# A change to a kernel

A Trainium2 kernel in raw Bass. Each change is traced through the code before it is run; then its result is given, and at the end why.

## The kernel

This version passes the check below. Parts that the changes do not touch are left out, as marked.

~~~python
from contextlib import ExitStack
import concourse.bass as bass
from concourse import mybir
F32 = mybir.dt.float32
BF16 = mybir.dt.bfloat16
I32 = mybir.dt.int32
ALU = mybir.AluOpType
AX_X = mybir.AxisListType.X
ACT = mybir.ActivationFunctionType
P = 128
B, S, D = 16, 112, 256
K = 375
# ... lines 13 to 18 left out
GS = G * S
E, SE, H = 8, 2, 512
HM = H // P
NH, HD = 16, 16
# ... lines 23 to 25 left out
DONE = tuple((2 * (i + 1) * GS + E * (P - 1)) // P for i in range(NG))
NTILE = DONE[-1]
SEG = NG * E
NV = 10
# ... lines 30 to 43 left out
def first_layer(nc, ctx, stages, then, dram, x_res, xh_moe, weight1, weight2, slots, expert_row, row_base, weights, mhalf, ps, bank, ident, ones, tiles_ready, scattered, new_semaphore, pool_semaphore, block):
    def sb(name, shape, dt=F32):
        return ctx.enter_context(nc.sbuf_tensor(name, shape, dt))
    def sem(name):
        return new_semaphore(name)
    rw1, rw2, rw3 = weights
    (ctxT, ctxn, mask_i, drop, keep, sc, scm, probs, pT, uT, qT, xhT, xh), (wk1, wv1, cT, ka, kr, va), (sw1, sw2, sw3, gluT) = stages
    add = drop
# ... lines 52 to 82 left out
    before = sb("before", [S, S])
# ... lines 84 to 94 left out
    index = sb("index", [S, G])
# ... lines 96 to 119 left out
    behind, within = (started[:].rearrange("p t e -> p (t e)")[:, k * B * NTILE:(k + 1) * B * NTILE].rearrange("p (b t) -> p b t", b=B) for k in range(2))
# ... lines 121 to 123 left out
    s = {n: sem(n) for n in (
# ... lines 125 to 132 left out
    s.update({n: pool_semaphore(n) for n in ("mask_in0", "mask_in1")})
# ... lines 134 to 144 left out
    def _(sp):
# ... lines 146 to 156 left out
        def keyed(b):
            sp.wait_ge(s["k3_ready"], b + 1)
            sp.dma_start(dram["kscr"][b].rearrange("s p x -> p s x"), ka[:, b % 2, :, :, :].rearrange("p s c k -> p s (c k)")).then_inc(s[f"k_out{b % 2}"], 16)
            if b < NV:
                sp.wait_ge(s["v_ready"], b + 1)
                sp.dma_start(dram["vscr"][b], va[:, b % 2, :, :, :].rearrange("p c h d -> p (c h d)")).then_inc(s[f"v_out{b % 2}"], 16)
# ... lines 163 to 178 left out
        for dst, name in ((g0_b, "g0"), (beta_b, "beta0")):
            sp.dma_start(dst[:], dram[name].rearrange("(o n) -> o n", o=1).to_broadcast([S, D])).then_inc(s["small_in"], 16)
# ... lines 181 to 183 left out
        sp.dma_start(sb3_b[:], dram["sb3"].rearrange("(o e) n -> o e n", o=1).to_broadcast([S, SE, D])).then_inc(s["small_in"], 16)
# ... lines 185 to 191 left out
        for dst, name in ((before, "before"), (iota, "iota"), (lower, "lower"), (steps, "steps"), (tiles, "tiles"), (region, "region"), (partition, "partition")):
            sp.dma_start(dst[:], dram[name]).then_inc(s["route_in"], 16)
        sp.wait_ge(s["zeros_ready"], 1)
        sp.dma_start(dram["xg"][E * REGION:ROWS, :].rearrange("(t p) d -> p t d", p=P),
                     zeros[:].unsqueeze(1).to_broadcast([P, E, D])).then_inc(s["idle_rows"], 16)
# ... lines 197 to 216 left out
        for q in range(2):
            sp.wait_ge(s[f"k_out{q}"], 16 * (B // 2))
            sp.wait_ge(s[f"v_out{q}"], 16 * (NV // 2))
# ... lines 220 to 224 left out
    def _(pool):
        n = Count()
        def load_mask(b):
            pool.dma_start(mask_i[:, b % 2, :], dram["mask"][b].to_broadcast([S, K])).then_inc(s[f"mask_in{b % 2}"], 16)
# ... lines 229 to 245 left out
        def add_bias(i):
            pool.wait_ge(s["sb3_ready"], 2)
            pool.wait_ge(s["xh1_ready"], (i + 1) * G)
            pool.tensor_tensor(x_res[:, i * G:(i + 1) * G, :], x_res[:, i * G:(i + 1) * G, :],
                               sb3_b[:, 0, :].unsqueeze(1).to_broadcast([S, G, D]), ALU.add).then_inc(s["sb3_added"], 1)
# ... lines 251 to 258 left out
        pool.memset(va[:], 1.0).then_inc(s["va_ready"], 1)
# ... lines 260 to 264 left out
        def scatter(i, batches=range(G)):
            pool.wait_ge(s["slots_ready"], i + 1)
            for b in (i * G + j for j in batches):
                for k in range(2):
                    pool.indirect_dma_start(out=dram["xg"], out_offset=bass.IndirectOffsetOnAxis(ap=places[0:S, k, b:b + 1], axis=0),
                                            in_=xh_moe[:, b, :], in_offset=None).then_inc(scattered, 16)
# ... lines 271 to 293 left out
        for e in range(E):
            if e % 2 == 0:
                pool.wait_ge(s["p12_ps"], (NG - 1) * U + G + e // 2 + 1)
            pool.indirect_dma_start(out=dram["xg"], out_offset=bass.IndirectOffsetOnAxis(ap=pads[:, e:e + 1], axis=0),
                                    in_=zeros[:], in_offset=None).then_inc(scattered, 16)
# ... lines 299 to 301 left out
    def _(v):
        V, done = nc.vector, s["dve"]
# ... lines 304 to 331 left out
        def scores(b):
            j = b % G
            v.wait_ge(s["s_ps"], b + 1)
            v.wait_ge(s["keep_ready"], b + 1)
            if b >= 2:
                v.wait_ge(s["p_ready"], b - 1)
            V.scalar_tensor_tensor(sc[:, b % 2, :], bank[4 + b % 2][0:S, 0:K], cq[:, j:j + 1], keep[:, j, :],
                                   ALU.add, ALU.mult).then_inc(s["s_read"], 1)
            v.wait_ge(s["s_read"], b + 1)
            V.tensor_tensor_reduce(out=scm[:, b % 2, :], in0=sc[:, b % 2, :], in1=add[:, j, :], scale=1.0,
                                   scalar=-3e38, op0=ALU.add, op1=ALU.max, accum_out=mx[:, j:j + 1]).then_inc(done, 1)
            v.wait_ge(done, n())
            V.tensor_scalar(nmx[:, j:j + 1], mx[:, j:j + 1], -1.0, None, ALU.mult).then_inc(s["max_ready"], 1)
# ... lines 345 to 366 left out
        def scaled(i, at):
            v.wait_ge(s["rstd_ready"], NORMS["a", i] + 1)
            for j in range(G):
                v.wait_ge(done, at - (G - 1 - j))
                V.scalar_tensor_tensor(o_sb[:, j, :], o_sb[:, j, :], rstd[:, j:j + 1], beta_b[:], ALU.mult, ALU.add).then_inc(done, 1)
                n()
        def added(i, at):
            for j in range(G):
                v.wait_ge(done, at - (G - 1 - j))
# ... lines 376 to 393 left out
        def keys(b):
# ... lines 395 to 397 left out
            V.tensor_tensor(kr[:], ps[:, 2:4, 0:KP], ka[:, b % 2, 0, :, :], ALU.subtract).then_inc(s["k_read"], 1)
# ... lines 399 to 421 left out
        def chosen(i, weight, one):
# ... lines 423 to 432 left out
            V.tensor_reduce(index[:], cand[:], axis=AX_X, op=ALU.min).then_inc(done, 1)
            v.wait_ge(done, n())
            V.tensor_tensor(one, over_tokens(iota[:]), wide(index[:]), ALU.is_equal).then_inc(done, 1)
# ... lines 436 to 469 left out
        def tiles_counted():
            V.memset(upto[:, 0, :], 0.0).then_inc(done, 1)
            v.wait_ge(done, n())
            V.tensor_tensor(over[:], counts[:].rearrange("p g e -> p (g e)").unsqueeze(2).to_broadcast([S, SEG, NT_E]),
                            steps[:].unsqueeze(1).to_broadcast([S, SEG, NT_E]), ALU.is_gt).then_inc(done, 1)
# ... lines 475 to 481 left out
            V.tensor_tensor(prod[:], lower[:].unsqueeze(1).to_broadcast([S, NG, E, E]),
                            ntile[:].unsqueeze(2).to_broadcast([S, NG, E, E]), ALU.mult).then_inc(done, 1)
# ... lines 484 to 486 left out
            V.tensor_tensor(first[:, 0:SEG].rearrange("p (g e) -> p g e", e=E), before_e[:],
                            before_g[:, 0:NG].unsqueeze(2).to_broadcast([S, NG, E]), ALU.add).then_inc(done, 1)
# ... lines 489 to 491 left out
        def segments_begun():
            v.wait_ge(done, n.now())
            V.tensor_tensor(started[:], tiles[:].unsqueeze(2).to_broadcast([S, NTILE, SEG]),
                            first[:, 1:].unsqueeze(1).to_broadcast([S, NTILE, SEG]), ALU.is_ge).then_inc(done, 1)
# ... lines 496 to 498 left out
        def experts_of_tiles():
# ... lines 500 to 510 left out
            V.tensor_copy(expert_row[:], expert_f[0:1, :]).then_inc(tiles_ready, 1)
            V.tensor_tensor(jump[:], at_first[:, 1:], at_first[:, 0:SEG], ALU.subtract).then_inc(done, 1)
            n()
        def rows_of_tiles():
            v.wait_ge(done, n.now())
            V.tensor_tensor(started[:], started[:], jump[:].unsqueeze(1).to_broadcast([S, NTILE, SEG]), ALU.mult).then_inc(done, 1)
# ... lines 517 to 519 left out
        def moves_of_tiles():
# ... lines 521 to 523 left out
            V.tensor_copy(row_base[:], base_f[0:1, :]).then_inc(tiles_ready, 1)
            V.scalar_tensor_tensor(shift[:], tiles[:], float(P), base_f[:], ALU.mult, ALU.subtract).then_inc(done, 1)
            n()
        def tiles_behind(k):
            v.wait_ge(done, n.now())
            V.tensor_tensor(behind, slot_f[:, k, :].unsqueeze(2).to_broadcast([S, B, NTILE]),
                            base_f[:].unsqueeze(1).to_broadcast([S, B, NTILE]), ALU.subtract).then_inc(done, 1)
# ... lines 531 to 534 left out
        def slots_of_outputs(k):
            v.wait_ge(done, n.now())
            V.scalar_tensor_tensor(within, behind, 0.0, within, ALU.is_ge, ALU.mult).then_inc(done, 1)
# ... lines 538 to 581 left out
        at = n.now()
        scaled(0, at)
        at = n.now()
# ... lines 585 to 587 left out
        for i in range(1, NG):
# ... lines 589 to 624 left out
            at = n.now()
            glu(i - 1, 6)
            scaled(i, at)
            at = n.now()
# ... lines 629 to 680 left out
    def _(a):
# ... lines 682 to 687 left out
        def turned_over(what, i, dst):
            for c in range(C):
                a.wait_ge(s["T_ps"], TURNS[what, i] * C + (c + 1))
                A(dst[:, c, :], bank[6 + c][:, 0:GS], ACT.Copy).then_inc(s["T_ready"], 1)
        def queries(i):
            for m in range(C):
                a.wait_ge(s["q_ps"], i * C + (m + 1))
                A(qT[:, m, :], bank[4 + m][:, 0:GS], ACT.Identity, bias=bqk[:, m:m + 1]).then_inc(s["q_ready"], 1)
        def gates_in_rows(i):
            a.wait_ge(s["lr_ps"], i + 1)
            A(lg_row[:], bank[6][0:E, 0:GS], ACT.Identity, bias=gb[:, 0:1]).then_inc(s["lr_ready"], 1)
# ... lines 699 to 707 left out
        def silus(i, m):
# ... lines 709 to 711 left out
            A(silu[:, m % 2, :], bank[up_in(i, m)[0]][:, 0:GS], ACT.Silu, bias=sb12[:, 0, m:m + 1]).then_inc(s["silu_ready"], 1)
        def keys(b):
# ... lines 714 to 716 left out
            A(ka[:, b % 2, 0, :, :], ps[:, 2:4, 0:KP], ACT.Copy).then_inc(s["k1_ready"], 1)
        def values(b):
# ... lines 719 to 723 left out
            A(va[0:KC, b % 2, 2, :, 0:HD], bank[hi][0:KC, 0:D].rearrange("p (h d) -> p h d", d=HD), ACT.Copy).then_inc(s["v_ready"], 1)
# ... lines 725 to 731 left out
        a.wait_ge(s["va_ready"], 1)
# ... lines 733 to 800 left out
    def _(t):
        mm = nc.tensor.matmul
# ... lines 803 to 826 left out
        def scores(b):
            i, j = divmod(b, G)
            t.wait_ge(s[f"ctx_in{j}"], (i + 1) * 48)
            if b >= 2:
                t.wait_ge(s["s_read"], b - 1)
            for c in range(C):
                last = mm(bank[4 + b % 2][0:S, 0:K], qT[:, c, j * S:(j + 1) * S], ctxT[:, j, c, 0:K], start=c == 0, stop=c == C - 1)
            last.then_inc(s["s_ps"], 1)
# ... lines 835 to 869 left out
        def up(i, m):
            if m == 0:
                t.wait_ge(s["shared_in"], 48)
                t.wait_ge(s["sh_read"], i * G)
                if i == 0:
                    t.wait_ge(s["v_ready"], G)
# ... lines 876 to 894 left out
        def keys(b):
            t.wait_ge(s[f"cT_in{b % 3}"], (b // 3 + 1) * 16)
            t.wait_ge(s["k_read"], b)
            if b > G:
                t.wait_ge(s["v_ready"], min(b, NV))
# ... lines 900 to 903 left out
        def values(b):
            if b < G:
                t.wait_ge(s["v_ready"], b)
# ... lines 907 to 913 left out
        def positions(i):
# ... lines 915 to 917 left out
            mm(bank[6][:, GE:2 * GE], ones[0:S, :], row, start=True, stop=True).then_inc(s["pos_ps"], 1)
# ... lines 919 to 937 left out
        mm(bank[5][0:S, 0:D], ones[0:1, 0:S], bo_row[:], start=False, stop=True).then_inc(s["fold_ps"], 1)
# ... lines 939 to 1049 left out
        t.wait_ge(s["v_ready"], NV)
# ... lines 1051 to 1054 left out
def routed_experts(nc, tensors, dram, expert_row, row_base, weights, weights_in, ps, bank, ident, always, tiles_ready, scattered, new_semaphore, pool_semaphore):
    def sem(name):
        return new_semaphore(name)
    rw1, rw2, rw3 = weights
    h1, h2, rows, rowsT, rb12, rb3, y, w12 = tensors
# ... lines 1060 to 1071 stand in the diff
            if n >= 2:
                sp.wait_ge(s["rT_ps"], n - 1)
            sp.dma_start(rows[:, q, :], xg[bass.ds(at, P), :]).then_inc(s[f"rows_in{q}"], 16)
            e = sp.value_load(expert_row[0:1, n:n + 1], min_val=0, max_val=E - 1)
# ... lines 1076 to 1096 stand in the diff
        def by_block(at):
            return at.rearrange("p (m t) -> p m t", m=HM)
        def bias(q, k):
            return rb12[:, q, k * HM:(k + 1) * HM].unsqueeze(2).to_broadcast([P, HM, P])
        def front(n):
# ... lines 1102 to 1108 left out
            V.tensor_tensor(by_block(h2[:, q, :]), by_block(bank[2 + 2 * q]), bias(q, 1), ALU.add).then_inc(s["h2_ready"], 1)
            v.wait_ge(s["silu_ready"], n + 1)
            v.wait_ge(s["h2_ready"], n + 1)
            V.tensor_tensor(h2[:, q, :], h1[:, q, :], h2[:, q, :], ALU.mult).then_inc(s["glu_ready"], 1)
        def back(n):
            q = n % 2
            if n >= 2:
# ... lines 1116 to 1122 stand in the diff
                front(n + 1)
            back(n)
            beside(n + 1)
    def scalar(a, beside):
        A = nc.scalar.activation
# ... lines 1128 to 1133 left out
        def expert_of(n):
            return a.value_load(expert_row[0:1, n:n + 1], min_val=0, max_val=E - 1)
# ... lines 1136 to 1139 left out
        a.wait_ge(tiles_ready, 1)
# ... lines 1141 to 1150 left out
        for n in range(LAST):
# ... lines 1152 to 1156 left out
            if n + 2 < NTILE:
                weights_out(n + 2, e, 1)
            beside(a, n + 1)
    def tensor(t, beside):
        mm = nc.tensor.matmul
# ... lines 1162 to 1169 left out
        def expert_of(n):
            return t.value_load(expert_row[0:1, n:n + 1], min_val=0, max_val=E - 1)
        def up(n):
            q = n % 2
            t.wait_ge(s["rT_ready"], n + 1)
            for k, (ready, sign) in enumerate((("w1_ready", "p1_ps"), ("w2_ready", "p2_ps"))):
                t.wait_ge(s[ready], n + 1)
                for m in range(HM):
                    block = slice(m * P, (m + 1) * P)
                    for c in range(C):
                        last = mm(bank[1 + 2 * q + k][:, block], w12[:, k, c, block], rowsT[:, q, c * P:(c + 1) * P], start=c == 0, stop=c == C - 1)
                last.then_inc(s[sign], 1)
# ... lines 1182 to 1191 stand in the diff
        rows_T(1)
        e = expert_of(0)
        up(0)
        for n in range(1, NTILE):
            ahead = expert_of(n)
            if n + 1 < NTILE:
# ... lines 1198 to 1203 left out
        down(LAST, e)
    return {"sync": sync, "gpsimd": gpsimd, "vector": vector, "scalar": scalar, "tensor": tensor}, s
def second_layer(nc, tensors, first, routed, dram, out, x_res, weight1, weight2, slots, mhalf, ps, bank, ident, new_semaphore, pool_semaphore):
    DEPTH = 3 * 2 * HD
    QUAD = 4
    yscr, kscr, vscr, qscr = (dram[n] for n in ("yscr", "kscr", "vscr", "qscr"))
    ((cT_1, cT_2, kst_1, vt, qst_1, kst_2, kst_3, va, pT, outT, heads, xhL, mxh, mr, mparts, mT, rec),
     (wq1, wo1, wf, vrT, cfT, bf_b, identb, stat, mv, rstd, yg, xh, xhT, qa, qr, kst_0, qst_0, wv1, cT_0)) = tensors
    kst, qst, cT = (kst_0, kst_1, kst_2, kst_3), (qst_0, qst_1), (cT_1, cT_0, cT_2)
    s = {n: new_semaphore("d_" + n) for n in (
        "weights_in", "wf_ps", "wf_ready", "identb_ready", "below_ready", "scaled", "added", "mixed", "xh_ready",
        "q_ps", "q1_ready", "q2_ready", "q3_ready", "q_out", "qs_in0", "qs_in1",
        "k_in0", "k_in1", "k_in2", "k_in3", "v_in0", "v_in1", "s_ps", "s_max", "m_ready", "mT_ps", "mT_ready", "clear", "ones_ready",
        "mrow_in0", "mrow_in1", "st_ps", "p_ready", "pv_ps", "outT_ready", "out_ps", "heads_ready", "o_ps", "x3_ready", "bf_added",
        "f_ps", "fl_ps", "bl_added", "res_ready", "res_out")}
    s.update({n: pool_semaphore("d_" + n) for n in ("y_in0", "y_in1", "y_in2", "y_in3")})
    s.update({n: first[n] for n in ("mv_ready", "rstd_ready", "T_ps", "T_ready", "dve", "pool", "cT_in0", "cT_in1", "cT_in2", "wv1_in",
# ... lines 1221 to 1226 left out
    EARLY = NG - 1
# ... lines 1228 to 1231 left out
    AHEAD, LAST = slice(0, G - 1), slice(G - 1, G)
# ... lines 1233 to 1240 left out
    PAIR = {("score", b, g): g % 2 for b in range(2) for g in range(8)}
    PAIR.update({use: n % 2 for n, use in enumerate(pair_uses())})
# ... lines 1243 to 1246 left out
    PAIR.update({("out", B - 2): 1, ("over", "f", NG - 2): 0, ("over", "o", NG - 1): 1, ("product", "o", NG - 1): 0,
                 ("product", "f", NG - 2): 1, ("product", "f", NG - 1): 0})
    def pair_read(use):
        what = use[0]
        if what == "score":
            return s["s_max"], use[1] * 8 + use[2] + 1
# ... lines 1253 to 1259 left out
    def pair_bank(use, k):
        return bank[2 * PAIR[use] + k]
    AHEAD_BANKS = {"o": [pair_bank(("over", "o", NG - 1), c) for c in range(C)], "f": [bank[5], bank[7]]}
    def out_bank(b):
        return pair_bank(("out", b), 0) if b < B - 1 else bank[6]
# ... lines 1265 to 1272 stand in the diff
    def late_load(b):
        return B + b - NV
    def load_key_copies(eng, b, a):
        eng.dma_start(kst[b % 4][a:DEPTH:3, :, :].rearrange("p h t -> p (h t)"),
                      kscr[b].rearrange("s (d g) x -> d s (g x)", d=HD)[:, 0:3:2 if a == 2 else 1, :][:, 0:2, :]).then_inc(s[f"k_in{b % 4}"], 16)
# ... lines 1278 to 1283 left out
    def ones_below(pool, b):
        pool.memset(kst[b][DEPTH:P, :, :].rearrange("p h t -> p (h t)"), 1.0).then_inc(s["ones_ready"], 1)
        pool.wait_ge(s["ones_ready"], b + 1)
    def zeros_below(pool, slot):
        pool.memset(qst[slot][DEPTH:P, :, :].rearrange("p h t -> p (h t)"), 0.0).then_inc(s["below_ready"], 1)
        pool.wait_ge(s["below_ready"], slot + 1)
    def split_queries(eng, i):
        eng.wait_ge(s["q1_ready"], (i + 1) * C)
        if i:
            eng.wait_ge(s["q_out"], i * 16)
        eng.tensor_copy(qa[:, 1, :, :], qr[:]).then_inc(s["q2_ready"], 1)
        eng.wait_ge(s["q2_ready"], 3 * i + 1)
        eng.tensor_tensor(qr[:], qr[:], qa[:, 1, :, :], ALU.subtract).then_inc(s["q2_ready"], 1)
    def split_rest(eng, i):
        eng.wait_ge(s["q2_ready"], 3 * i + 2)
        eng.tensor_copy(qa[:, 2, :, :], qr[:]).then_inc(s["q2_ready"], 1)
        eng.wait_ge(s["q2_ready"], 3 * i + 3)
        eng.tensor_tensor(qa[:, 0, :, :], qr[:], qa[:, 2, :, :], ALU.subtract).then_inc(s["q3_ready"], 1)
        eng.wait_ge(s["q3_ready"], i + 1)
    def since(m):
        return [(i, m - DONE[i]) for i in range(EARLY)]
    def sync(sp):
        def load_values(b):
            sp.dma_start(vt[:, b % 2, :, :, :].rearrange("p c h d -> p (c h d)"), vscr[b]).then_inc(s[f"v_in{b % 2}"], 16)
        def maxima(b):
            i, j = divmod(b, G)
            sp.wait_ge(s["mT_ready"], b + 1)
            sp.wait_ge(s["below_ready"], min(i, 1) + 1)
            for k in range(3):
                sp.dma_start(qst[i % 2][DEPTH + k:DEPTH + k + 1, :, j * S:(j + 1) * S], mT[k * NH:(k + 1) * NH, b % 2, :]).then_inc(s[f"mrow_in{b % 2}"], 16)
# ... lines 1314 to 1317 left out
        sp.wait_ge(routed["p2_ps"], NTILE)
# ... lines 1319 to 1335 left out
    def add_bias(pool, i):
        pool.wait_ge(s["xh_ready"], (NORMS["f", i] + 1) * G)
        pool.wait_ge(s["weights_in"], 16 * 6)
        at = x_res[:, i * G:(i + 1) * G, :]
        nc.gpsimd.tensor_tensor(at, at, bf_b[:].unsqueeze(1).to_broadcast([S, G, D]), ALU.add).then_inc(s["bf_added"], 1)
# ... lines 1341 to 1345 left out
    def gather(pool, i, j):
        b = i * G + j
        for q in range(2):
            pool.wait_ge(routed[f"y_out{q}"], (DONE[i] + 1 - q) // 2 * 16)
        if i:
            pool.wait_ge(s["mixed"], 2 * (b - G + 1))
        for k in range(2):
# ... lines 1353 to 1372 stand in the diff
                for k in range(2):
                    pool.wait_ge(s["scaled"], 2 * j + k + 1)
# ... lines 1375 to 1388 stand in the diff
            gather(pool, i, j)
        combine(i)
        rstd_of(pool, n, NORMS["q", i])
        split_queries(pool, i)
        split_rest(pool, i)
# ... lines 1394 to 1398 left out
        rstd_of(pool, n, NORMS["f", i] + 1, LAST)
# ... lines 1400 to 1409 left out
    def normalized(v, i, norm, js=slice(0, G)):
        v.wait_ge(s["mv_ready"], MV + norm + 1)
        v.wait_ge(s["rstd_ready"], MV + norm + 1)
        for j in range(js.start, js.stop):
            v.tensor_scalar(xh[:, j, :], x_res[:, i * G + j, :], mv[:, j, 0:1], rstd[:, j:j + 1],
# ... lines 1415 to 1422 left out
    def vector_beside(v, n, m):
        if m == 13:
            v.tensor_copy(identb[:], ident[:]).then_inc(s["identb_ready"], 1)
            v.wait_ge(s["wf_ps"], 1)
            v.tensor_tensor(wf[:], wf[:], bank[7].rearrange("p (c n) -> p c n", c=C), ALU.add).then_inc(s["wf_ready"], 1)
        for i, t in since(m):
            if 3 <= t <= 4:
                for j in range(2 * (t - 3), 2 * (t - 2)):
                    combined(v, i, j)
            elif t == 5:
                v.wait_ge(s["mixed"], (i + 1) * 2 * G)
# ... lines 1434 to 1439 stand in the diff
            v.wait_ge(s["s_ps"], b * 8 + (g + 1))
            p = 2 * PAIR["score", b, g]
            V.tensor_reduce(mxh[:, 2 * g:2 * g + 2], ps[0:S, p:p + 2, 0:K], axis=AX_X, op=ALU.max).then_inc(s["s_max"], 1)
        def negated_parts(b):
            base, slot = b * 4, b % 2
            v.wait_ge(s["s_max"], b * 8 + 8)
# ... lines 1446 to 1454 left out
        def turned(b):
# ... lines 1456 to 1458 left out
            V.tensor_copy(mT[:, b % 2, :], mT_at(b)).then_inc(s["mT_ready"], 1)
        def finish(b):
            v.wait_ge(s["out_ps"], b + 1)
            out_ps = out_bank(b)[0:S, :].rearrange("p (h d) -> p h d", d=32)
            V.reciprocal(rec[:].unsqueeze(2), out_ps[:, :, HD:HD + 1]).then_inc(s["heads_ready"], 1)
            v.wait_ge(s["heads_ready"], b * 2 + 1)
            V.tensor_tensor(heads[:, b, :].rearrange("p (h d) -> p h d", d=HD), out_ps[:, :, 0:HD],
                            rec[:].unsqueeze(2).to_broadcast([S, NH, HD]), ALU.mult).then_inc(s["heads_ready"], 1)
# ... lines 1467 to 1470 left out
        def attended(i, js=slice(0, G)):
            for j in range(js.start, js.stop):
                at, count = part_of("o", i, j)
                v.wait_ge(s["o_ps"], i * G + count)
                V.tensor_tensor(x_res[:, i * G + j, :], at, x_res[:, i * G + j, :], ALU.add).then_inc(s["x3_ready"], 1)
        def bias_added(js):
            v.wait_ge(s["xh_ready"], NORMS["f", NG - 1] * G + js.stop)
            v.wait_ge(s["weights_in"], 16 * 6)
            at = x_res[:, (NG - 1) * G + js.start:(NG - 1) * G + js.stop, :]
            V.tensor_tensor(at, at, bf_b[:].unsqueeze(1).to_broadcast([S, js.stop - js.start, D]), ALU.add).then_inc(s["bl_added"], 1)
        def results(i, js=slice(0, G)):
            if i < NG - 1:
                v.wait_ge(s["bf_added"], i + 1)
            else:
                v.wait_ge(s["bl_added"], 1 + (js == LAST))
            for j in range(js.start, js.stop):
                at, count = part_of("f", i, j)
                if i < NG - 1:
                    v.wait_ge(s["f_ps"], i * G + count)
                else:
                    v.wait_ge(s["fl_ps"], count)
                V.tensor_tensor(x_res[:, i * G + j, :], at, x_res[:, i * G + j, :], ALU.add).then_inc(s["res_ready"], 1)
# ... lines 1493 to 1502 stand in the diff
        V.memset(bank[7][:], 0.0).then_inc(s["clear"], 1)
        for b in range(B - 1):
            what, i = blocks_in(b)
            kind, k = NORMALIZED.get(b, (None, None))
            ahead_of = b + 2 < B
# ... lines 1508 to 1514 left out
            elif kind == "q":
# ... lines 1516 to 1529 left out
            elif what == "f":
# ... lines 1531 to 1543 left out
        v.wait_ge(s["x3_ready"], i * G + LAST.stop)
# ... lines 1545 to 1551 left out
    def query_out(a, i, m, at):
        a.wait_ge(s["q_ps"], i * C + (m + 1))
        if m == 0 and i:
            a.wait_ge(s["q3_ready"], i)
        nc.scalar.activation(qr[:, m, :], at[:, 0:GS], ACT.Copy, scale=0.25).then_inc(s["q1_ready"], 1)
    def chunk_out(a, what, i, c, at):
        a.wait_ge(s["T_ps"], TN + TURNS[what, i] * C + (c + 1))
        nc.scalar.activation(xhT[:, c, :], at[:, 0:GS], ACT.Copy).then_inc(s["T_ready"], 1)
# ... lines 1560 to 1568 left out
    def scalar_beside(a, m):
        if m == 3:
            a.wait_ge(first["sh_read"], B)
            for q in range(2):
                a.wait_ge(s[f"k_out{q}"], B // 2 * 16)
                a.wait_ge(s[f"v_out{q}"], NV // 2 * 16)
# ... lines 1575 to 1580 left out
        elif m == 8:
            a.dma_start(bf_b[:], dram["bf"].rearrange("(o n) -> o n", o=1).to_broadcast([S, D])).then_inc(s["weights_in"], 16)
# ... lines 1583 to 1599 left out
    def scalar(a):
        A = nc.scalar.activation
        def late_values(b):
            lo, hi = late_banks(b)
            a.wait_ge(s["v_ps"], b + 1)
            A(va[:, b - NV, 0:2, :, 0:HD], bank[lo][0:KC, :].rearrange("p (c h d) -> p c h d", c=2, d=HD), ACT.Copy)
            A(va[:, b - NV, 2, :, 0:HD], bank[hi][0:KC, 0:D].rearrange("p (h d) -> p h d", d=HD), ACT.Copy).then_inc(s["v_ready"], 1)
        def turned_over(what, i):
            for c in range(C):
                chunk_out(a, what, i, c, pair_bank(("over", what, i), c))
# ... lines 1610 to 1613 left out
        def last_turned(k):
            a.wait_ge(s["T_ps"], TAIL + k + 1)
            A(xhL[:, :, AHEAD.stop * S:GS], bank[6][:, 0:C * S].rearrange("p (c t) -> p c t", c=C), ACT.Copy).then_inc(s["T_ready"], 1)
# ... lines 1617 to 1624 left out
                a.wait_ge(s["st_ps"], (b * 4 + q) * NKC + (k + 1))
                A(pT[:, q % 2, k, :], bank[4 + k][0:KC, 0:QUAD * S], ACT.Exp).then_inc(s["p_ready"], 1)
        def keep_outputs(b):
            a.wait_ge(s["pv_ps"], b + 1)
            A(outT[:].rearrange("p q t -> p (q t)"), bank[7][:, 0:GS], ACT.Copy).then_inc(s["outT_ready"], 1)
# ... lines 1630 to 1640 stand in the diff
        late_values(NV + 3)
        late_values(NV + 4)
        load_keys(a, 3)
        late_values(NV + 5)
        store_queries(a, EARLY - 1)
        for b in range(B - 1):
            what, i = blocks_in(b)
            exps(b, 0, range(2))
            if b:
                keep_outputs(b - 1)
                if b + 1 < NV:
# ... lines 1652 to 1663 left out
            if what == "q":
                for m in range(C):
                    query_out(a, i, m, pair_bank(("product", what, i), m))
# ... lines 1667 to 1676 left out
        ahead_turned(0, AHEAD_BANKS["o"])
        exps(b, 2)
        exps(b, 3)
        keep_outputs(b)
        last_turned(2)
# ... lines 1682 to 1687 stand in the diff
            last = nc.tensor.transpose(at[:, j * S:(j + 1) * S], src[:, j, c * P:(c + 1) * P], ident[0:S, 0:S])
        last.then_inc(s["T_ps"], 1)
    def query_half(t, m, at):
        for c in range(C):
            last = nc.tensor.matmul(at[:, 0:GS], wq1[:, c, m * P:(m + 1) * P], xhT[:, c, :], start=c == 0, stop=c == C - 1)
        last.then_inc(s["q_ps"], 1)
    def tensor_beside(t, m, part):
# ... lines 1695 to 1699 left out
        for i, tt in since(m):
            if tt == 7:
# ... lines 1702 to 1709 left out
                chunk_over(t, xh, part, bank[7])
            elif tt == 8:
# ... lines 1712 to 1715 left out
                query_half(t, part, bank[7])
    def tensor(t):
        mm = nc.tensor.matmul
        def late_values(b):
            m = late_load(b)
            lo, hi = late_banks(b)
# ... lines 1722 to 1731 stand in the diff
            last.then_inc(s["v_ps"], 1)
        def turn_over(what, i, src):
            for c in range(C):
                chunk_over(t, src, c, pair_bank(("over", what, i), c))
        def queries(i):
            t.wait_ge(s["T_ready"], TN + TURNS["q", i] * C + C)
            for m in range(C):
                query_half(t, m, pair_bank(("product", "q", i), m))
        def project(what, i, w, sign):
            t.wait_ge(s["T_ready"], TN + TURNS[what, i] * C + C)
            for j in range(G):
                for c in range(C):
                    last = mm(o_of(PAIR["product", what, i], j), xhT[:, c, j * S:(j + 1) * S], w[:, c, :], start=c == 0, stop=c == C - 1)
                last.then_inc(s[sign], 1)
        def scores(b, g):
            i, j = divmod(b, G)
            for k in range(2):
                h = 2 * g + k
                last = mm(pair_bank(("score", b, g), k)[0:S, 0:K], qst[i % 2][0:DEPTH, h, j * S:(j + 1) * S], kst[b % 4][0:DEPTH, h, 0:K], start=True, stop=True)
            last.then_inc(s["s_ps"], 1)
        def maxima_T(b):
            t.wait_ge(s["m_ready"], b * 4 + 4)
            nc.tensor.transpose(mT_at(b), mparts[:, b % 2, :, :].rearrange("p s h -> p (s h)"),
                                identb[0:S, 0:S]).then_inc(s["mT_ps"], 1)
# ... lines 1756 to 1759 left out
        def transposed(b, q, ks=range(NKC)):
            i, j = divmod(b, G)
            for k in ks:
                if b or q:
                    t.wait_ge(s["p_ready"], (b * 4 + (q - 1)) * NKC + (k + 1))
                for h in range(QUAD):
                    last = mm(bank[4 + k][:, h * S:(h + 1) * S], kst[b % 4][:, QUAD * q + h, k * KC:k * KC + P],
                              qst[i % 2][:, QUAD * q + h, j * S:(j + 1) * S], start=True, stop=True)
                last.then_inc(s["st_ps"], 1)
        def outputs(b, q):
            t.wait_ge(s["p_ready"], (b * 4 + q) * NKC + NKC)
            for k in range(NKC):
                for h in range(QUAD):
                    values = vt[0:KC, b % 2] if b < NV else va[:, b - NV]
                    last = mm(bank[7][32 * h:32 * h + HD + 1, q * S:(q + 1) * S], values[:, k, QUAD * q + h, :],
# ... lines 1775 to 1778 left out
            t.wait_ge(s["outT_ready"], b + 1)
            for q in range(QUAD):
                last = nc.tensor.transpose(out_bank(b)[0:S, q * P:(q + 1) * P], outT[:, q, :], ident[:])
            last.then_inc(s["out_ps"], 1)
        arrived(0)
# ... lines 1784 to 1799 stand in the diff
        late_values(NV + 1)
        for g in range(6, 8):
            t.wait_ge(s["s_max"], g - 1)
# ... lines 1803 to 1822 stand in the diff
            def score(g):
                if ahead_of:
                    t.wait_ge(*pair_read(EARLIER["score", b + 2, g]))
                    scores(b + 2, g)
            if ahead_of:
# ... lines 1828 to 1832 left out
            if b < NV:
                t.wait_ge(s[f"v_in{b % 2}"], (b // 2 + 1) * 16)
            elif b == NV:
                t.wait_ge(s["va_ready"], 2)
            transposed(b, 0, range(2))
# ... lines 1838 to 1847 stand in the diff
                outputs_T(b - 1)
            transposed(b, 1, range(2, NKC))
            score(2)
            t.wait_ge(s["mT_ready"], b + 2)
            outputs(b, 0)
            score(3)
            transposed(b, 2, range(2))
            if what is not None:
# ... lines 1856 to 1860 left out
                turn_over(what, i, heads[:, i * G:(i + 1) * G, :] if what == "o" else xh)
# ... lines 1862 to 1872 left out
            elif what == "o":
                project("o", i, wo1, "o_ps")
            elif what == "f":
# ... lines 1876 to 1888 left out
        def project_part(what, js, w):
            for j in range(js.start, js.stop):
                at = o_of(PAIR["product", what, NG - 1], j) if j < LAST.start else bank[4][0:S, 0:D]
# ... lines 1892 to 1903 left out
        t.wait_ge(s["s_max"], B * 8)
# ... lines 1905 to 1942 left out
def build_program(nc, dram, outs):
    with ExitStack() as ctx, ExitStack() as semaphores:
        def sb(name, shape, dt=F32):
            return ctx.enter_context(nc.sbuf_tensor(name, shape, dt))
        def sem(name):
            return semaphores.enter_context(nc.semaphore(name))
        def named(stack, tensors):
            return [stack.enter_context(nc.sbuf_tensor(name, shape, dt)) for name, shape, dt in tensors]
        ps = ctx.enter_context(nc.psum_tensor("ps", [P, 8, 512], F32))
        bank = [ps[:, k, :] for k in range(8)]
# ... lines 1953 to 1959 left out
        expert_row = sb("expert_row", [1, NTILE], I32)
        row_base = sb("row_base", [1, NTILE], I32)
        always, tiles_ready, scattered = sem("always"), sem("tiles_ready"), sem("scattered")
        nc.sync.sem_inc(always, 1)
        dram = dict(dram)
        for name, shape, dt in (
                ("xg", [ROWS, D], F32), ("yscr", [NTILE * P, D], F32), ("kscr", [B, 3, P, C * KP], BF16),
                ("vscr", [B, P, NKC * NH * (HD + 1)], F32), ("qscr", [NG, 3, P, C * GS], BF16)):
            dram[name] = nc.dram_tensor(name, shape, dt, kind="Internal").ap()
# ... lines 1969 to 1991 left out
        def then(first):
# ... lines 1993 to 2003 left out
            experts, routed = routed_experts(nc, of_experts + [w12], dram, expert_row, row_base, weights, first["rw_in"], ps, bank, ident, always,
                                             tiles_ready, scattered, sem, sem)
            return experts, second_layer(nc, (own, ahead), first, routed, dram, outs["out"], x_res, weight1, weight2, slots, mhalf,
                                         ps, bank, ident, sem, sem)
        block = ctx.enter_context(nc.Block())
        first_layer(nc, lent, (attention, projected, (sw1, sw2, sw3, gluT)), then, dram, x_res, xh_moe, weight1, weight2,
                    slots, expert_row, row_base, weights, mhalf, ps, bank, ident, ones, tiles_ready, scattered, sem, sem, block)
# ... lines 2011 to 2041 left out
def kernel(**inputs):
# ... lines 2043 to 2047 left out
    dram = {name[3:]: nc.dram_tensor(name, a.shape, mybir.dt.from_np(a.dtype), kind="ExternalInput").ap()
# ... lines 2049 to 2053 left out
~~~

## The check

Each version is built for the chip and then run in the instruction-level simulator with its race detector on. The run must end, and the outputs must be finite and agree with the reference within bounds. A version can fail by a data race, a semaphore race, a deadlock, NaN or inf, wrong values, a read of memory that it has not written, or a refusal by the build. The simulator fills memory that was never written with NaN and refuses most reads of bytes that still belong to an earlier tile.

## Change 1, to the kernel above

~~~diff
--- before.py
+++ after.py
@@ -1060,12 +1060,20 @@
     s = {n: sem("c_" + n) for n in (
         "rows_in0", "rows_in1", "rT_ps", "rT_ready", "p1_ps", "p2_ps", "h1_ready", "silu_ready", "h2_ready",
         "glu_ready", "y_ps", "y_ready", "bias_in0", "bias_in1", "w1_ready", "w2_ready")}
-    s.update({n: pool_semaphore("c_" + n) for n in ("y_out0", "y_out1", "rb3_in0", "rb3_in1")})
+    s.update({n: sem("c_" + n) for n in ("rb3_in0", "rb3_in1")})
+    s.update({n: pool_semaphore("c_" + n) for n in ("y_out0", "y_out1")})
     xg, yscr = dram["xg"], dram["yscr"]
     LAST = NTILE - 1
+    def y_bank(n):
+        return bank[6 - n % 2]
     def sync(sp):
         sp.wait_ge(tiles_ready, 2)
         sp.wait_ge(scattered, 16 * (2 * B + E))
+        def load_last_bias(n, e):
+            if n >= 2:
+                sp.wait_ge(s["y_ready"], n - 1)
+            sp.dma_start(rb3[:, n % 2, :], dram["rb3"][bass.ds(e, 1), :].to_broadcast([P, D])).then_inc(s[f"rb3_in{n % 2}"], 16)
+        behind = None
         for n in range(NTILE):
             q = n % 2
             at = sp.value_load(row_base[0:1, n:n + 1], min_val=0, max_val=ROWS - P)
@@ -1076,21 +1084,16 @@
             if n >= 2:
                 sp.wait_ge(s["h2_ready"], n - 1)
             sp.dma_start(rb12[:, q, :], dram["rb12"][bass.ds(e, 1), :].rearrange("o (p x) -> (o p) x", p=P)).then_inc(s[f"bias_in{q}"], 16)
+            if n:
+                load_last_bias(n - 1, behind)
+            behind = e
+        load_last_bias(LAST, behind)
     def gpsimd(pool, beside):
-        pool.wait_ge(tiles_ready, 2)
-        pool.wait_ge(scattered, 16 * (2 * B + E))
-        def load_bias(n):
-            e = pool.value_load(expert_row[0:1, n:n + 1], min_val=0, max_val=E - 1)
-            pool.dma_start(rb3[:, n % 2, :], dram["rb3"][bass.ds(e, 1), :].to_broadcast([P, D])).then_inc(s[f"rb3_in{n % 2}"], 16)
         def store(n):
             pool.wait_ge(s["y_ready"], n + 1)
             pool.dma_start(yscr[n * P:(n + 1) * P, :], y[:, n % 2, :]).then_inc(s[f"y_out{n % 2}"], 16)
-        load_bias(0)
-        load_bias(1)
         for n in range(NTILE):
             store(n)
-            if n + 2 < NTILE:
-                load_bias(n + 2)
             beside(n + 1)
     def vector(v, beside):
         V = nc.vector
@@ -1116,7 +1119,7 @@
                 v.wait_ge(s[f"y_out{q}"], n // 2 * 16)
             v.wait_ge(s[f"rb3_in{q}"], (n // 2 + 1) * 16)
             v.wait_ge(s["y_ps"], n + 1)
-            V.tensor_tensor(y[:, q, :], bank[6][:, 0:D], rb3[:, q, :], ALU.add).then_inc(s["y_ready"], 1)
+            V.tensor_tensor(y[:, q, :], y_bank(n)[:, 0:D], rb3[:, q, :], ALU.add).then_inc(s["y_ready"], 1)
         front(0)
         for n in range(NTILE):
             if n + 1 < NTILE:
@@ -1182,10 +1185,10 @@
         def down(n, e):
             q = n % 2
             t.wait_ge(s["glu_ready"], n + 1)
-            if n:
-                t.wait_ge(s["y_ready"], n)
+            if n >= 2:
+                t.wait_ge(s["y_ready"], n - 1)
             for m in range(HM):
-                last = mm(bank[6][:, 0:D], h2[:, q, m * P:(m + 1) * P], rw3[:, e, m, :], start=m == 0, stop=m == HM - 1)
+                last = mm(y_bank(n)[:, 0:D], h2[:, q, m * P:(m + 1) * P], rw3[:, e, m, :], start=m == 0, stop=m == HM - 1)
             last.then_inc(s["y_ps"], 1)
         t.wait_ge(tiles_ready, 2)
         rows_T(0)
@@ -1265,8 +1268,7 @@
     def o_of(pair, j):
         return bank[2 * pair + j // 2][0:S, (j % 2) * D:(j % 2 + 1) * D]
     def mT_at(b):
-        at = ps[0:3 * NH, 7, GS:GS + S // 2] if b else ps[0:3 * NH, 0, 0:S // 2]
-        return at.bitcast(BF16)
+        return ps[0:3 * NH, 7 if b else 5, GS:GS + S // 2].bitcast(BF16)
     def queries_in(b):
         i = b // G
         return s[f"qs_in{i % 2}"], (i // 2 + 1) * 3 * 16
@@ -1353,20 +1355,21 @@
             pool.indirect_dma_start(out=yg[:, j, k, :], out_offset=None, in_=yscr[0:DONE[i] * P, :],
                                     in_offset=bass.IndirectOffsetOnAxis(ap=slots[0:S, k, b:b + 1], axis=0)).then_inc(s[f"y_in{j}"], 16)
     def gpsimd_beside(pool, n, m):
-        if m == 4:
-            ones_below(pool, 0)
+        if m in (4, 8, 9, 11):
+            ones_below(pool, (4, 8, 9, 11).index(m))
         elif m == 6:
             zeros_below(pool, 0)
+        elif m == 12:
+            zeros_below(pool, 1)
+        elif m == 13:
+            pool.memset(va[:, :, :, :, HD:HD + 1], 1.0).then_inc(s["va_ready"], 1)
+            pool.wait_ge(s["va_ready"], 2)
         for i, t in since(m):
             if 1 <= t <= 2:
                 for j in range(2 * (t - 1), 2 * t):
                     gather(pool, i, j)
             elif t == 5:
                 rstd_of(pool, n, NORMS["q", i])
-            elif t == 10 and i + 1 < EARLY:
-                split_queries(pool, i)
-            elif t == 11 and i + 1 < EARLY:
-                split_rest(pool, i)
     def gpsimd(pool, n):
         def combine(i):
             for j in range(G):
@@ -1375,14 +1378,8 @@
                     if k:
                         pool.wait_ge(s["added"], 2 * j + k)
                     pool.tensor_tensor(x_res[:, i * G + j, :], x_res[:, i * G + j, :], yg[:, j, k, :], ALU.add).then_inc(s["added"], 1)
-        ones_below(pool, 1)
-        ones_below(pool, 2)
         split_queries(pool, EARLY - 1)
         split_rest(pool, EARLY - 1)
-        ones_below(pool, 3)
-        zeros_below(pool, 1)
-        pool.memset(va[:, :, :, :, HD:HD + 1], 1.0).then_inc(s["va_ready"], 1)
-        pool.wait_ge(s["va_ready"], 2)
         i = NG - 1
         for j in range(G):
             pool.wait_ge(s["p_ready"], (2 * j + 2) * NKC)
@@ -1434,6 +1431,10 @@
                 mean_var(v, n, i)
             elif t == 6:
                 normalized(v, i, NORMS["q", i])
+            elif t == 9 and i + 1 < EARLY:
+                split_queries(v, i)
+            elif t == 10 and i + 1 < EARLY:
+                split_rest(v, i)
     def vector(v, n):
         V, done = nc.vector, s["dve"]
         def maximum(b, g):
@@ -1493,10 +1494,10 @@
         for g in range(8):
             maximum(0, g)
         negated_parts(0)
-        for g in range(2):
+        for g in range(4):
             maximum(1, g)
         turned(0)
-        for g in range(2, 8):
+        for g in range(4, 8):
             maximum(1, g)
         negated_parts(1)
         v.wait_ge(s["v_ready"], B)
@@ -1630,11 +1631,11 @@
         def load_values(b):
             a.dma_start(vt[:, b % 2, :, :, :].rearrange("p c h d -> p (c h d)"), vscr[b]).then_inc(s[f"v_in{b % 2}"], 16)
         for c in range(C):
-            chunk_out(a, "q", EARLY - 1, c, bank[7 - c])
+            chunk_out(a, "q", EARLY - 1, c, bank[7 - 2 * c])
         late_values(NV)
         load_keys(a, 2)
         for m in range(C):
-            query_out(a, EARLY - 1, m, bank[7 - m])
+            query_out(a, EARLY - 1, m, bank[7 - 2 * m])
         late_values(NV + 1)
         late_values(NV + 2)
         load_queries(a, 1)
@@ -1682,6 +1683,8 @@
         ahead_turned(3, AHEAD_BANKS["f"])
         last_turned(5)
     def late_banks(b):
+        if b == NV:
+            return 4, 6
         return (6, 7) if b % 2 else (4, 5)
     def chunk_over(t, src, c, at):
         for j in range(G):
@@ -1722,10 +1725,14 @@
             t.wait_ge(s[f"cT_in{m % 3}"], (m // 3 + 1) * 16)
             if b == NV:
                 t.wait_ge(s["wv1_in"], 2 * 16)
-            t.wait_ge(s["v_ready"], b - 1)
-            if b == NV + 1:
+            t.wait_ge(s["v_ready"], b - 1 + (b == NV + 1))
+            if b == NV:
+                t.wait_ge(routed["y_ready"], NTILE)
+            elif b == NV + 1:
                 t.wait_ge(s["q1_ready"], EARLY * C)
             for k in range(NKC):
+                if b == B - 2 and k == 2:
+                    t.wait_ge(s["mT_ready"], 1)
                 for c in range(C):
                     last = mm(bank[lo if k < 2 else hi][0:KC, (k % 2) * D:(k % 2 + 1) * D], cT[m % 3][:, c, k * KC:(k + 1) * KC],
                               wv1[:, c, :], start=c == 0, stop=c == C - 1)
@@ -1784,16 +1791,16 @@
         scores(0, 0)
         scores(0, 1)
         t.wait_ge(s["xh_ready"], EARLY * G)
-        t.wait_ge(routed["y_ready"], NTILE)
+        t.wait_ge(routed["y_ready"], NTILE - 1)
         for c in range(C):
-            chunk_over(t, xh, c, bank[7 - c])
+            chunk_over(t, xh, c, bank[7 - 2 * c])
         late_values(NV)
         for g in range(2, 4):
             t.wait_ge(s["s_max"], g - 1)
             scores(0, g)
         t.wait_ge(s["T_ready"], TN + EARLY * C)
         for m in range(C):
-            query_half(t, m, bank[7 - m])
+            query_half(t, m, bank[7 - 2 * m])
         for g in range(4, 6):
             t.wait_ge(s["s_max"], g - 1)
             scores(0, g)
@@ -1803,20 +1810,16 @@
             scores(0, g)
         late_values(NV + 2)
         arrived(1)
-        for g in range(2):
+        for g in range(8):
             t.wait_ge(s["s_max"], 8 + g - 1)
             scores(1, g)
-        t.wait_ge(s["identb_ready"], 1)
-        t.wait_ge(s["s_max"], 8 + 1)
-        maxima_T(0)
-        t.wait_ge(s["mT_ready"], 1)
-        for g in range(2, 8):
-            t.wait_ge(s["s_max"], 8 + g - 1)
-            scores(1, g)
-            if g % 2:
-                late_values(NV + 2 + g // 2)
-        t.wait_ge(s["v_ready"], B)
-        t.wait_ge(s["clear"], 1)
+            if g == 3:
+                t.wait_ge(s["identb_ready"], 1)
+                t.wait_ge(s["v_ready"], NV + 3)
+                maxima_T(0)
+            if g in (1, 3, 5):
+                late_values(NV + 3 + g // 2)
+        t.wait_ge(s["v_ready"], B - 1)
         for b in range(B - 1):
             what, i = blocks_in(b)
             ahead_of = b + 2 < B
@@ -1838,10 +1841,14 @@
             if b:
                 outputs(b - 1, 3)
             score(1)
+            if b == 0:
+                t.wait_ge(s["v_ready"], B)
             transposed(b, 0, range(2, NKC))
             transposed(b, 1, range(2))
             if b:
                 t.wait_ge(s["outT_ready"], b)
+            else:
+                t.wait_ge(s["clear"], 1)
             maxima_T(b + 1)
             if b:
                 t.wait_ge(*pair_read(EARLIER["out", b - 1]))
~~~

### Trace

**1. Hunks, in order.**
- Semaphores: `rb3_in0/1` now come from `sem`. `y_bank(n)` gives bank 6 for even n and bank 5 for odd n. SP gains `load_last_bias` and the carried value `behind`.
- Pool experts: the `tiles_ready` and `scattered` waits and `load_bias` go.
- `back` and `down` use `y_bank`; `down` waits `y_ready >= n-1` from n=2.
- `mT_at(0)` moves from bank 0 to bank 5, columns 448 on.
- `gpsimd_beside`: `ones_below` 1, 2, 3 at m = 8, 9, 11, `zeros_below(1)` at 12, the `va` ones at 13. The query splits for i = 0 and 1 leave Pool, and the memsets leave the later Pool function.
- Vector takes the splits at t = 9 and 10; `turned(0)` follows `maximum(1,3)`.
- Scalar and TensorE: chunks and query halves use banks 7 and 5; `late_banks(NV)` is (4, 6); new waits in `late_values`, the prologue and trip b=0.

**2. Constants.** GS = 4·112 = 448 and B = 16, so NG = 4 and EARLY = 3. DONE = (1912, 2808, 3704, 4600)//128 = (14, 21, 28, 35), so NTILE = 35 and LAST = 34.

**3. rb3 on SP: can the queue block itself?** At trip n SP waits `h2_ready >= n-1`, then for bias n-1 `y_ready >= n-2`, that is `back(n-3)`. VectorE runs front(0), front(1), back(0), front(2), back(1). Trip 1 loads bias 0 with no wait, and trip 2 loads bias 1. Trip 20 loads bias 19 after `back(17)`, whose bias came in trip 18. The tail loads 34 after `y_ready` 33, so `back(32)` has left slot 0. No cycle appears, and that wait also keeps one DMA in flight per semaphore. `behind` is held across one trip, as `ahead` is on TensorE.

**4. Waits removed from Pool.** `store(n)` waits `y_ready >= n+1`. That descends from the row loads, which SP issues after `tiles_ready` and `scattered`. Nothing on Pool reads `expert_row` any more. The order survives through `pool.wait_ge(s["y_ready"], n + 1)`.

**5. Two y banks.** down(2) writes bank 6 after `y_ready` 1, when back(0) has read it; down(34) waits 33, so back(32) has read. Did up(n) rely on the stronger wait to protect banks 1 to 4? If it follows down(n-2), that call still waits `glu_ready >= n-1`, so front(n-2) has finished with them, silu included. The bank of `rows_T` and the last first-layer reader of bank 5 are in omitted lines.

**6. Prologue banks.** Chunks in 7 and 5 wait `y_ready` 34: tile 33 was the last in bank 5, tile 34 is in bank 6. late(10) in (4, 6) waits 35. late(11) in (6, 7) waits `v_ready` 11 and `q1_ready` 6, which frees banks 6, 7 and 5. late(12) in (4, 5) comes after that on the same queue. `maxima_T(0)` waits `v_ready` 13, so late(12) has been read out of bank 5. late(14) holds its k=2 writes for `mT_ready` 1, so no TensorE write meets the VectorE read in bank 5.

**7. Order of the new prologue.** TensorE issues scores(1,0..1), late(13), scores(1,2..3), `maxima_T(0)`, late(14), scores(1,4). VectorE does maxima (1,0..3), then `turned(0)`. scores(1,3) needs `s_max` 10, and VectorE supplies 10 before it waits for the transpose. No cycle.

**8. Trip b = 0.** Banks 4 and 5 need late(14) read, covered by `v_ready` 15. Bank 6 needs late(15), covered by the new wait for `v_ready` B before `range(2, NKC)`. Bank 7 is cleared by VectorE, and `maxima_T(1)` waits `clear`. All three uses have a line.

**9. Splits on VectorE.** For i=0 they run at m = 23 and 24, for i=1 at 30 and 31. `q2_ready` climbs 1 to 6 on VectorE; Pool adds 7 to 9 only after `q1_ready` 6, and `query_out` for i=2 waits `q3_ready` 2. So the two incrementing engines are ordered. The store between trips 0 and 1 is in omitted lines.

**10. Memsets moved into the expert loop.** Previously `ones_below` 1 to 3, `zeros_below(1)` and the `va` memset ran after the Pool loop, behind store(34) and so `y_ready` 35. Now m=8 follows store(7), `y_ready` 8, with 27 tiles still to run. Are those bytes free then? `kst_1, qst_1, kst_2, kst_3, va` stand in the first tensor list, passed as `own`. `kst_0, qst_0`, which were already filled at m = 4 and 6, stand in the second, `ahead`.

**11. Do the sizes allow disjoint memory?** Approximate bytes per partition. kst: 16 heads × about 378 × 2 = 12.1 KB, three are 36 KB. qst_1: 16·448·2 = 14.3 KB. va: 6·3·16·17·4 = 19.6 KB. The moved tensors total about 70 KB.

Live during the tiles:
- `x_res` 16.4 KB;
- rw1, rw2, rw3 at 8·2·512, 8·2·512 and 8·4·256 elements: 98 KB in fp32, 49 KB in bf16;
- expert buffers, about 20 KB or more;
- the `ahead` list, about 60 KB (kst_0 12, qst_0 14, yg 8, qa, qr, xh, xhT, weights).

With fp32 weights that is about 265 KB; with bf16 about 216 KB. The Trainium skill's SBUF page gives about 208 KiB usable. The dtypes are unprinted, but the fp32 case cannot be disjoint, and the bf16 case barely reaches the limit before smaller tensors.

**12. Corroboration.** The second SP function has `sp.wait_ge(routed["p2_ps"], NTILE)`, a wait for the last up projection. SP has no PSUM business, so this fits its next loads landing on bytes read for those matmuls. The first own tensors, cT_1, cT_2, kst_1, vt, qst_1, kst_2, kst_3, sum to about 63 KB, close to rw1 plus rw2 in fp32. The allocation lines are omitted, so this is inference.

**13. Consequence.** `ones_below(pool, 1)` at m=8 is ordered only after `y_ready` 8. ScalarE and TensorE go on reading expert weights and buffers through tile 34. No printed wait lies between, so the memset and those reads are unordered, and partitions 96 to 127 would also hold 1.0 or 0.0 afterwards.

**14. Weighing.** Bank and semaphore changes each close on a printed wait. The early memsets lost their only ordering against the expert stage, and the sizes make shared bytes likely. The forecast is a data race met during the tiles, with corrupted weights second. A pass remains possible if the unseen layout puts these five tensors on dead first-layer memory.

Verdict before the run: it fails with a data race (chance of passing: 35 in 100).

### Result

The version read memory that it had not written, or went out of bounds.

~~~text
RuntimeError: Attempt to read data for sbuf tensor rw1 (id: 52) accessed memory that's potentially conflicting with
  - kst_1 (line 1957, 
~~~

## Trying a fix

Steps 10 to 13 found this fault: the message's rw1 is still read as expert weights while kst_1, filled by `ones_below` at m = 8, likely shares its bytes. Its list is cut after kst_1; kst_2, kst_3, qst_1 and va in `own` carry the same risk.

~~~diff
--- before.py
+++ after.py
@@ -1356,13 +1356,8 @@
                                     in_offset=bass.IndirectOffsetOnAxis(ap=slots[0:S, k, b:b + 1], axis=0)).then_inc(s[f"y_in{j}"], 16)
     def gpsimd_beside(pool, n, m):
-        if m in (4, 8, 9, 11):
-            ones_below(pool, (4, 8, 9, 11).index(m))
+        if m == 4:
+            ones_below(pool, 0)
         elif m == 6:
             zeros_below(pool, 0)
-        elif m == 12:
-            zeros_below(pool, 1)
-        elif m == 13:
-            pool.memset(va[:, :, :, :, HD:HD + 1], 1.0).then_inc(s["va_ready"], 1)
-            pool.wait_ge(s["va_ready"], 2)
         for i, t in since(m):
             if 1 <= t <= 2:
@@ -1379,6 +1374,12 @@
                         pool.wait_ge(s["added"], 2 * j + k)
                     pool.tensor_tensor(x_res[:, i * G + j, :], x_res[:, i * G + j, :], yg[:, j, k, :], ALU.add).then_inc(s["added"], 1)
+        ones_below(pool, 1)
+        ones_below(pool, 2)
         split_queries(pool, EARLY - 1)
         split_rest(pool, EARLY - 1)
+        ones_below(pool, 3)
+        zeros_below(pool, 1)
+        pool.memset(va[:, :, :, :, HD:HD + 1], 1.0).then_inc(s["va_ready"], 1)
+        pool.wait_ge(s["va_ready"], 2)
         i = NG - 1
         for j in range(G):
~~~

All five memsets again follow `store(34)`, hence `y_ready` 35 and the last expert product. Their relative order is that of the passing version, so `ones_ready`, `below_ready` and `va_ready` keep their counts. The bias loads on SP, the two y banks, the new prologue and the splits on VectorE stay. The main risk is a second fault among those, in omitted lines such as the banks of `rows_T`; the printed waits show none. Chance of passing: 82 in 100.

The patched version passed the check.

The run confirms that moving the five memsets behind `store(34)` cures the fault; the patched version was not run on a chip. It gives up their overlap with the expert loop and keeps the rest of the change. The memsets moved together, so no run shows that each had to. The try's "Steps 10 to 13" takes in too much: step 13's "unordered" is false for late tiles, since `back(10)` waits for `store(8)`.

## Why change 1 failed

The rule that most reads of bytes now holding another tensor are refused is the checker's, and the sharing comes from its message. Before the change the Pool program order protected the weights: the memset of slot 1 stood after the whole expert loop, behind `store(34)` and its wait for `y_ready` 35.

On a chip (not run) the memset would overwrite weights on partitions 96 to 127 with the bytes of 1.0 in the dtype of `kst_1`, so results would be harmed.

The trace in hindsight. Steps 10 to 12 found the early memset and the likely overlap. Step 13 went wrong: "No printed wait lies between, so the memset and those reads are unordered". It assumed that nothing ties Pool's progress to the tiles. The printed `v.wait_ge(s[f"y_out{q}"], n // 2 * 16)` does: at n = 10 it asks for 80, so `back(10)` cannot run until `store(8)`, which Pool issues after the memset and its wait on `ones_ready`.

SP's row load for tile 33 follows `load_last_bias(31, …)`, which waits `y_ready` 30, so `up(33)` follows too. `w12` is indexed without `q`, so its refill from `rw1` for tile 34 has to come after `up(33)` has read it, though the copy's own wait is not printed. A read that is certain to find another tensor's bytes is one that the check refuses in most cases, as here, so step 14 and the verdict, which forecast a data race, named the wrong kind of failure. Reads around tiles 8 and 9 may still be unordered, but the message reports the ownership conflict.

Step 12 treats the `p2_ps` wait as evidence about matmul reads. `up` reads `w12`, so `rw1` is likely reached through a copy, which that wait covers only indirectly. The recounted sizes stand: 8192 elements, 32 KiB in fp32 for each weight. Step 14's "lost their only ordering against the expert stage" overlooks the same `y_out` wait. Its "each close on a printed wait" says too much as well: step 5 had left the bank of `rows_T` and the last first-layer reader of bank 5 to omitted lines, and step 9 had left a store there.

To carry over. When a write to a tensor is moved into a loop that still uses memory the tensor may share, check who last reads those bytes, then check whether the loop's own waits place later reads after the write: that makes it a certain overwrite and not merely a race.
